# A change to a kernel

A Trainium2 kernel in Tile for eight cores. Each change is traced through the code before it is run; then its result is given, and at the end why.

## The inputs

From the reference program:

~~~python
kernel_name = 'mk_adj_preln_d1_adj_r2_3937d6'
_drawn_inputs = setup_float32
def setup_float32(seed: int=0):
    np.random.seed(seed)
    _w = jnp.asarray
    def _rec_inputs():
        import jax
        import jax.numpy as jnp
        _gk = jax.random.key(0)
        x = 7.22e-05 + 1 * jax.random.normal(jax.random.fold_in(_gk, 1), (8, 2048, 128), jnp.float32)
        _a = jax.random.bernoulli(jax.random.fold_in(_gk, 2), 0.000976562, (2048, 2048))
        _a = jnp.logical_or(_a, jnp.swapaxes(_a, -1, -2))
        _a = jnp.logical_or(_a, jnp.eye(2048, dtype=bool))
        _af = _a.astype(jnp.float32)
        _af = _af * jax.random.uniform(jax.random.fold_in(_gk, 3), (2048, 2048), jnp.float32, 0.05, 0.119748)
        adj = _af
        return (x, adj)
    x, adj = _rec_inputs()
    def _L0_gnn_setup():
        import jax, jax.numpy as jnp
        import numpy as np
        B, N, F_IN, F_OUT = (8, 2048, 128, 128)
        key = jax.random.key(0)
        k1, k2, k3 = jax.random.split(key, 3)
        H = jax.random.normal(k1, (B, N, F_IN), dtype=jnp.float32)
        W = jax.random.normal(k2, (F_IN, F_OUT), dtype=jnp.float32) * (1.0 / np.sqrt(F_IN))
        A = jax.random.normal(k3, (N, N), dtype=jnp.float32) * (1.414 * np.sqrt(2.0 / (N + N)))
        return {'H': H, 'W': W, 'A': A}
    _L0_gnn_all = _L0_gnn_setup()
    _L0_gnn_in = {k: v for k, v in _L0_gnn_all.items() if k in ('W',)}
    del _L0_gnn_all
    return {'x': x, 'adj': adj, 'L0_gnn_W': _L0_gnn_in['W']}
def setup_float32(seed=0):
    import zlib
    import numpy as np
    out = dict(_drawn_inputs(seed))
    spreads = {}
    factors = {}
    for name, (base, spread) in spreads.items():
        noise = np.random.default_rng([zlib.crc32(name.encode()), seed]).standard_normal(out[name].shape)
        drawn = base * np.exp(spread * noise) if base else spread * noise
        out[name] = jnp.asarray(drawn.astype(out[name].dtype))
    for name, factor in factors.items():
        out[name] = (out[name] * factor).astype(out[name].dtype)
    return out
def setup_inputs():
    return {k: jnp.asarray(v).astype(jnp.bfloat16) for k, v in setup_float32(0).items()}
~~~

## The kernel

This version passes the check below.

~~~python
from concourse import bass, mybir
from concourse.libnrt import ArmIdentity, get_dma_mask_from_physical
from concourse.masks import make_identity
F32 = mybir.dt.float32
BF = mybir.dt.bfloat16
ALU = mybir.AluOpType
ACT = mybir.ActivationFunctionType
AX = mybir.AxisListType
ET = mybir.EngineType
B, N, F = 8, 2048, 128
NR = 8
NB = N // NR
T = 16
EPS = 1e-5
N_ARMS = 512
WARM1 = 20
WARM2 = 12
TINY = 2e-35
def input_shard_spec():
    return {"x": (None, ("core_a", "core_b", "hbm"), None)}
def _chip_of(arm):
    base = arm.logical - arm.logical % 8
    chip = {}
    for k in range(N_ARMS):
        a = ArmIdentity(k, n=N_ARMS)
        if base <= a.logical < base + 8 and a.node_id_4 == arm.node_id_4:
            chip[a.logical - base] = a.pa
    assert len(chip) == 8 and all(p.rid == arm.pa.rid for p in chip.values())
    return chip
def _plan():
    plan = {}
    for k in range(N_ARMS):
        arm = ArmIdentity(k, n=N_ARMS)
        chip = _chip_of(arm)
        masks = {r: get_dma_mask_from_physical(chip[r].phys, chip[0].phys) for r in range(1, NR)}
        plan[arm.logical, arm.node_id_4] = (arm.logical % 8, chip[0], masks)
    return plan
PLAN = _plan()
def kernel(tc, ins, outs):
    nc = tc.nc
    x, adj, W = ins["x"], ins["adj"], ins["L0_gnn_W"]
    out = outs[0]
    from contextlib import ExitStack
    with ExitStack() as st:
        pool = st.enter_context(tc.sbuf_pool(name="sb", bufs=1))
        psa = st.enter_context(tc.psum_pool(name="psa", bufs=6))
        psb = st.enter_context(tc.psum_pool(name="psb", bufs=2))
        tmpp = st.enter_context(tc.sbuf_pool(name="tmpp", bufs=3))
        def bank():
            return psa.tile([128, 512], F32, name="bank")
        def side():
            return psb.tile([128, 512], F32, name="side")
        H = [pool.tile([128, T, F], BF, name=f"H{b}") for b in range(B)]
        G = [pool.tile([128, NR, 2 * F], BF, name=f"G{b}") for b in range(B - 1)]
        O = [pool.tile([128, 2 * F], BF, name=f"O{b}") for b in range(B - 1)]
        G7 = [pool.tile([64, NR, 2 * F], BF, name=f"G7{h}") for h in range(2)]
        O7 = [pool.tile([128, F], BF, name=f"O7{h}") for h in range(2)]
        PA = pool.tile([128, NR, T], F32, name="PA")
        tcc = st.enter_context(
            tc.collective(
                replica_groups=[list(range(8))],
                shared_outs=[h[:] for h in H] + [g[:] for g in G + G7] + [PA[:]],
                sems=20,
            )
        )
        sem_d, sem_lh, sem_lo = tcc.sems[17:20]
        xs = pool.tile([128, B, 2, F], BF, name="xs")
        xf = xs[:].rearrange("p b j f -> p b (j f)")
        xv = x[:, :, :].rearrange("b (p j) f -> p b (j f)", j=2)
        for k in range(2):
            nc.scalar.dma_start(out=xf[:, 2 * k : 2 * k + 2, :], in_=xv[:, 2 * k : 2 * k + 2, :])
        w = pool.tile([F, F], BF, name="w")
        nc.scalar.dma_start(out=w[:], in_=W[:, :])
        p_sp = nc.sync.partition_id()
        p_dve = nc.vector.partition_id()
        acol = pool.tile([128, T, NB], BF, name="acol")
        arow = [pool.tile([128, N], BF, name=f"arow{i}") for i in range(2)]
        acol_src = adj[:, bass.ds(p_sp * NB, NB)].rearrange("(p t) n -> p t n", t=T)
        for i in range(2):
            nc.sync.dma_start(out=arow[i][:], in_=adj[bass.ds(p_sp * NB + 128 * i, 128), :])
        CUTS = tuple(range(0, T + 2, 2))
        for lo, hi in zip(CUTS, CUTS[1:]):
            nc.sync.dma_start(out=acol[:, lo:hi, :], in_=acol_src[:, lo:hi, :])
        nc.sync.dma_start(out=xf[:, 4:8, :], in_=xv[:, 4:8, :])
        st.enter_context(tc.manual_schedule(engines={ET.DVE, ET.PE, ET.Activation, ET.Pool}))
        ident = pool.tile([128, 128], BF, name="ident")
        make_identity(nc, ident[:])
        perm = pool.tile([128, 2, 2, 128], BF, name="perm")
        nc.gpsimd.memset(perm[:], 0.0)
        for j in range(2):
            nc.gpsimd.tensor_copy(
                out=perm[:, :, j, 64 * j : 64 * j + 64], in_=ident[:].rearrange("p (k h) -> p h k", h=2)
            )
        junk = pool.tile([128, 256], BF, name="junk")
        nc.vector.memset(junk[:], 0.0)
        def warm(n, ps):
            for _ in range(n):
                nc.tensor.matmul(ps[:, 0:NB], junk[:, 0:128], junk[:], start=True, stop=True)
        epst = pool.tile([128, 1], F32, name="epst")
        nc.vector.memset(epst[:], EPS)
        tiny = pool.tile([128, 1], F32, name="tiny")
        nc.vector.memset(tiny[:], TINY)
        dummy = pool.tile([128, 1], F32, name="dummy")
        nc.scalar.activation(out=dummy[:], in_=epst[:], func=ACT.Sqrt)
        sel = pool.tile([128, NB], BF, name="sel")
        for j in range(2):
            nc.vector.tensor_copy(
                out=sel[:, 128 * j : 128 * j + 128].rearrange("k (q e) -> k q e", e=8),
                in_=ident[:, bass.ds(p_dve * 16, 16)].unsqueeze(2).to_broadcast([128, 16, 8]),
            )
        neg = pool.tile([128, 8], F32, name="neg")
        nc.vector.tensor_reduce(
            out=neg[:], in_=ident[:].rearrange("p (q e) -> p e q", e=8), axis=AX.X, op=ALU.add, negate=True
        )
        neg7 = pool.tile([128, 4, 2], F32, name="neg7")
        nc.vector.tensor_reduce(
            out=neg7[:], in_=ident[:].rearrange("p (j q e) -> p e j q", j=2, e=4), axis=AX.X, op=ALU.add, negate=True
        )
        x7 = pool.tile([128, 2, F], BF, name="x7")
        hw7 = pool.tile([128, 2, F], BF, name="hw7")
        warm(WARM1, side())
        stt = pool.tile([128, 2 * B, 6], F32, name="stats")
        small = {n: pool.tile([128, 2 * B], F32, name=n) for n in ("mean", "df", "v4", "rs")}
        c = pool.tile([128, B, 2, F], BF, name="c")
        cT = pool.tile([128, B, NB], BF, name="cT")
        hw = pool.tile([128, B, 2, F], BF, name="hw")
        def stats(b, j):
            nc.vector.bn_stats(out=stt[:, 2 * b + j, :], in_=xs[:, b, j, :])
        def moments(b, stage):
            mean, df, v4, _ = [small[n][:, 2 * b : 2 * b + 4] for n in ("mean", "df", "v4", "rs")]
            q = stt[:, 2 * b : 2 * b + 4, :]
            if stage == 0:
                nc.vector.tensor_tensor(out=df, in0=q[:, :, 1], in1=q[:, :, 4], op=ALU.subtract)
                nc.vector.tensor_tensor(out=v4, in0=q[:, :, 2], in1=q[:, :, 5], op=ALU.add)
                nc.vector.tensor_tensor(out=mean, in0=q[:, :, 1], in1=q[:, :, 4], op=ALU.add)
            elif stage == 1:
                nc.vector.tensor_tensor(out=df, in0=df, in1=df, op=ALU.mult)
                nc.vector.tensor_scalar(out=mean, in0=mean, scalar1=-0.5, scalar2=None, op0=ALU.mult)
            elif stage == 3:
                nc.vector.tensor_tensor(out=mean, in0=q[:, :, 1], in1=q[:, :, 4], op=ALU.add)
                nc.vector.tensor_scalar(out=mean, in0=mean, scalar1=-0.5, scalar2=None, op0=ALU.mult)
            else:
                nc.vector.scalar_tensor_tensor(out=v4, in0=v4, scalar=4.0 / F, in1=df, op0=ALU.mult, op1=ALU.add)
        def variance(b):
            df, v4 = [small[n][:, 2 * b : 2 * b + 4] for n in ("df", "v4")]
            q = stt[:, 2 * b : 2 * b + 4, :]
            nc.gpsimd.tensor_tensor(out=df, in0=q[:, :, 1], in1=q[:, :, 4], op=ALU.subtract)
            nc.gpsimd.tensor_tensor(out=v4, in0=q[:, :, 2], in1=q[:, :, 5], op=ALU.add)
            nc.gpsimd.tensor_tensor(out=df, in0=df, in1=df, op=ALU.mult)
            nc.gpsimd.tensor_scalar(out=v4, in0=v4, scalar1=4.0 / F, scalar2=None, op0=ALU.mult)
            nc.gpsimd.tensor_tensor(out=v4, in0=v4, in1=df, op=ALU.add)
        def deviation(b):
            v4 = small["v4"][:, 2 * b : 2 * b + 4]
            nc.scalar.activation(out=v4, in_=v4, func=ACT.Sqrt, bias=epst[:], scale=0.25)
        def inverse(b):
            nc.vector.reciprocal(out=small["rs"][:, 2 * b : 2 * b + 4], in_=small["v4"][:, 2 * b : 2 * b + 4])
        def normalize(b, j, eng):
            k = 2 * b + j
            eng.tensor_scalar(
                out=c[:, b, j, :], in0=xs[:, b, j, :], scalar1=small["mean"][:, k : k + 1],
                scalar2=small["rs"][:, k : k + 1], op0=ALU.add, op1=ALU.mult,
            )
        def center(b, j):
            k = 2 * b + j
            nc.vector.tensor_scalar(
                out=c[:, b, j, :], in0=xs[:, b, j, :], scalar1=small["mean"][:, k : k + 1], scalar2=0.0,
                op0=ALU.add, op1=ALU.max,
            )
        def recenter(b, j, eng):
            k = 2 * b + j
            eng.tensor_scalar(
                out=c[:, b, j, :], in0=xs[:, b, j, :], scalar1=small["mean"][:, k : k + 1], scalar2=1.0, op0=ALU.add,
                op1=ALU.mult,
            )
        def flip(b0):
            ps = side()
            for k in range(4):
                nc.tensor.matmul(
                    ps[:, 128 * k : 128 * k + 128], c[:, b0 + k // 2, k % 2, :], ident[:], start=True, stop=True
                )
            return ps
        def rectify(b, ps, k):
            nc.scalar.activation(
                out=cT[:, b, :], in_=ps[:, NB * k : NB * k + NB], func=ACT.Relu,
            )
        def own(b, j):
            return cT[:, b, 128 * j : 128 * j + 128]
        def times_w(b, ps, k):
            for j in range(2):
                o = NB * k + 128 * j
                nc.tensor.matmul(ps[:, o : o + 128], own(b, j), w[:], start=True, stop=True)
        def scale_hw(b0, ps):
            for k in range(4):
                b, j = b0 + k // 2, k % 2
                rs = small["rs"][:, 2 * b + j : 2 * b + j + 1]
                src = ps[k // 2][:, 128 * j : 128 * j + 128]
                if k < 2:
                    nc.scalar.activation(out=hw[:, b, j, :], in_=src, func=ACT.Copy, scale=rs)
                else:
                    nc.vector.tensor_scalar(out=hw[:, b, j, :], in0=src, scalar1=rs, scalar2=None, op0=ALU.mult)
        def keep_hw(b, ps, k):
            nc.scalar.copy(out=hw[:, b, :, :], in_=ps[:, NB * k : NB * k + NB].rearrange("p (j f) -> p j f", j=2))
        def send_h(b):
            inc = tcc.remote_dma_broadcast_einops(
                H[b][:], hw[:, b, :, :], remote_sem=tcc.sems[b], local_sem=sem_lh,
                repeat="R (q e) j f -> S (R q) (e j) f", sizes={"e": 8, "j": 2},
            )
            tcc.wait_inc(tcc.sems[b], inc, acquire=[H[b][:]])
        S = pool.tile([128, T, NB], BF, name="S")
        P = pool.tile([128, T], F32, name="P")
        PAIRS = [(0, 2), (2, 4), (4, 6), (6, 8), (8, 10), (10, 12), (12, 13), (13, 14), (14, 15), (15, 16)]
        banks = {}
        def rows(i, g):
            lo, hi = PAIRS[g]
            if i == 0:
                banks[g] = side() if g in (6, 7) else bank()
            art = arow[i][:].rearrange("p (m t) -> p m t", t=T)
            for t in range(lo, hi):
                o = NB * (t - lo) + 128 * i
                nc.tensor.matmul(
                    banks[g][:, o : o + 128], art[:, :, t], ident[:], start=(i == 0 and t == lo), stop=False
                )
        def cols(g, act):
            lo, hi = PAIRS[g]
            ps = banks[g]
            nc.tensor.matmul(ps[:, 0 : NB * (hi - lo)], ident[:], acol[:, lo:hi, :], start=False, stop=True)
            for t in range(lo, hi):
                src = ps[:, NB * (t - lo) : NB * (t - lo) + NB].rearrange("k (i j) -> k j i", j=2)
                dst = S[:, t, :].rearrange("k (j i) -> k j i", j=2)
                if act:
                    nc.scalar.activation(out=dst, in_=src, func=ACT.Relu, accum_out=P[:, t : t + 1])
                else:
                    nc.vector.tensor_scalar(
                        out=dst, in0=src, scalar1=0.0, scalar2=0.0, op0=ALU.max, op1=ALU.add,
                        accum_out=P[:, t : t + 1],
                    )
        for b, j in ((0, 0), (0, 1), (1, 0), (1, 1)):
            stats(b, j)
        moments(0, 0)
        stats(2, 0)
        moments(0, 1)
        moments(0, 2)
        deviation(0)
        for b in (0, 1):
            for j in range(2):
                center(b, j)
        inverse(0)
        stats(2, 1)
        stats(3, 0)
        stats(3, 1)
        f0 = flip(0)
        rectify(0, f0, 0)
        rectify(1, f0, 1)
        for g in range(4):
            rows(0, g)
        g01 = [side(), side()]
        for b in range(2):
            times_w(b, g01[b], 0)
        for k in range(3):
            moments(2, k)
        scale_hw(0, g01)
        deviation(2)
        for g in range(4, 6):
            rows(0, g)
        for g in range(3):
            rows(1, g)
        cols(0, False)
        inverse(2)
        for b in (2, 3):
            for j in range(2):
                normalize(b, j, nc.gpsimd)
        send_h(0)
        rows(1, 3)
        cols(1, True)
        for g in range(4, 6):
            rows(1, g)
        cols(2, False)
        for i in range(2):
            rows(i, 6)
        cols(3, True)
        for i in range(2):
            rows(i, 7)
        cols(4, False)
        cols(5, True)
        for i in range(2):
            rows(i, 8)
        cols(6, False)
        cols(7, False)
        for i in range(2):
            rows(i, 9)
        cols(8, True)
        cols(9, False)
        f2 = flip(2)
        rectify(2, f2, 0)
        rectify(3, f2, 1)
        g2 = side()
        spare = bank()
        warm(3, spare)
        times_w(2, g2, 0)
        times_w(3, g2, 1)
        warm(1, spare)
        keep_hw(2, g2, 0)
        keep_hw(3, g2, 1)
        pinc = tcc.remote_dma_broadcast_einops(
            PA[:], P[:], remote_sem=sem_d, local_sem=sem_lh, repeat="R p t -> S p R t",
        )
        tcc.wait_inc(sem_d, pinc, acquire=[PA[:]])
        send_h(1)
        for b, j in ((4, 0), (4, 1), (5, 0), (5, 1)):
            stats(b, j)
        moments(4, 3)
        for j in range(2):
            recenter(4, j, nc.gpsimd)
        send_h(2)
        send_h(3)
        warm(WARM2 - 2, spare)
        dsum = pool.tile([128, T], F32, name="dsum")
        dl = pool.tile([128, T], F32, name="dl")
        PIECES = ((0, 4), (4, T))
        for lo, hi in PIECES:
            nc.vector.tensor_reduce(
                out=dsum[:, lo:hi], in_=PA[:, :, lo:hi].rearrange("p r t -> p t r"), axis=AX.X, op=ALU.add
            )
        for lo, hi in PIECES:
            nc.scalar.activation(out=dsum[:, lo:hi], in_=dsum[:, lo:hi], func=ACT.Sqrt, bias=tiny[:])
        recenter(5, 0, nc.vector)
        recenter(5, 1, nc.vector)
        nc.vector.reciprocal(out=dl[:, 0:4], in_=dsum[:, 0:4])
        y = {}
        def product(b, j, t):
            if t == 0 and j == 0:
                y[b] = bank()
            nc.tensor.matmul(
                y[b][:, F * j : F * j + F], L[t][:, 128 * j : 128 * j + 128], H[b][:, t, :],
                start=(t == 0 and j == 0), stop=(t == T - 1 and j == 1),
            )
        nd = pool.tile([128, 2], F32, name="nd")
        nd7 = pool.tile([128, 2], F32, name="nd7")
        dd = pool.tile([128, 2, T], BF, name="dd")
        def split_degrees():
            nc.vector.tensor_copy(out=dd[:, 0, :], in_=dl[:])
            nc.vector.tensor_tensor(out=dd[:, 1, :], in0=dl[:], in1=dd[:, 0, :], op=ALU.subtract)
        def own_degrees():
            ps = bank()
            rhs = dd[:].rearrange("k a t -> k (a t)")
            nc.tensor.matmul(
                ps[:, 0 : 2 * T], sel[:, 0:128], rhs, start=True, stop=True
            )
            for h in range(2):
                o = 2 * T * (h + 1)
                nc.tensor.matmul(
                    ps[:, o : o + 2 * T], sel[:, h:NB:2], rhs, start=True, stop=True
                )
            pick = pool.tile([128, 2, 2, 8], F32, name="pick")
            for a in range(2):
                nc.vector.tensor_tensor(
                    out=pick[:, :, a, :], in0=ps[:, T * a : T * a + T].rearrange("p (e j) -> p j e", j=2),
                    in1=neg[:].unsqueeze(1).to_broadcast([128, 2, 8]), op=ALU.mult,
                )
            nc.vector.tensor_reduce(out=nd[:], in_=pick[:].rearrange("p j a e -> p j (a e)"), axis=AX.X, op=ALU.add)
            return ps
        def last_degrees(ps):
            pick7 = pool.tile([128, 2, 2, 4, 2], F32, name="pick7")
            for h in range(2):
                o = 2 * T * (h + 1)
                nc.vector.tensor_tensor(
                    out=pick7[:, h],
                    in0=ps[:, o : o + 2 * T].rearrange("p (a e g j) -> p g a e j", a=2, g=2, j=2)[:, h],
                    in1=neg7[:].unsqueeze(1).to_broadcast([128, 2, 4, 2]), op=ALU.mult,
                )
            nc.vector.tensor_reduce(out=nd7[:], in_=pick7[:].rearrange("p h a e j -> p h (a e j)"), axis=AX.X, op=ALU.add)
        def last_hw():
            ps = side()
            for h in range(2):
                for j in range(2):
                    nc.tensor.matmul(
                        ps[:, F * h : F * h + F], perm[:, h, j, :], hw[:, B - 1, j, :], start=(j == 0), stop=(j == 1)
                    )
            return ps
        outv = out[:, :, :].rearrange("b (r p j) f -> b p r (j f)", r=NR, j=2)
        tmps = {}
        def post(b, j):
            if b not in tmps:
                tmps[b] = tmpp.tile([128, 2, F], F32, name="tmp")
            nc.vector.scalar_tensor_tensor(
                out=tmps[b][:, j, :], in0=y[b][:, F * j : F * j + F], scalar=nd[:, j : j + 1], in1=hw[:, b, j, :],
                op0=ALU.mult, op1=ALU.add,
            )
        def close(b, js):
            lo, hi = js
            nc.vector.scalar_tensor_tensor(
                out=O[b][:, F * lo : F * hi], in0=tmps[b][:, lo:hi, :].rearrange("p j f -> p (j f)"), scalar=0.0,
                in1=xf[:, b, F * lo : F * hi], op0=ALU.max, op1=ALU.add,
            )
        def keep(b):
            nc.scalar.dma_start(out=outv[b, :, 0, :], in_=O[b][:])
        def gather(b):
            sem = tcc.sems[B + b]
            for arm in tc.SwitchCoreId([ET.Pool, ET.SP], n=N_ARMS):
                rank, root, masks = PLAN[arm.logical, arm.node_id_4]
                if rank == 0:
                    tcc.wait_inc(sem, sum(m.bit_count() for m in masks.values()), acquire=[G[b][:]])
                    nc.sync.dma_start(out=outv[b, :, 1:, :], in_=G[b][:, 1:, :])
                else:
                    tcc.remote_dma(
                        G[b][:, rank, :], O[b][:], remote_sem=sem, local_sem=sem_lo,
                        pid=root.pnc, routing_id=root.rid, dma_engine_mask=masks[rank],
                    )
        out7 = out[B - 1].rearrange("(r k h j) f -> r h j k f", r=NR, h=2, j=2)
        outg = out[B - 1].rearrange("(r k h j) f -> h k r (j f)", r=NR, h=2, j=2)
        def half(h):
            yh = bank()
            for t in range(T):
                nc.tensor.matmul(
                    yh[:, 0:F], L[t][:, h:NB:2],
                    H[B - 1][:, t, :], start=(t == 0), stop=(t == T - 1),
                )
            return yh
        def finish_half(h, yh):
            tmp = tmpp.tile([128, F], F32, name="tmp7")
            nc.vector.scalar_tensor_tensor(
                out=tmp[:], in0=yh[:, 0:F], scalar=nd7[:, h : h + 1], in1=hw7[:, h, :], op0=ALU.mult, op1=ALU.add,
            )
            nc.vector.scalar_tensor_tensor(
                out=O7[h][:], in0=tmp[:], scalar=0.0, in1=x7[:, h, :], op0=ALU.max, op1=ALU.add,
            )
        def keep_half(h):
            for j in range(2):
                nc.gpsimd.dma_start(out=out7[0, h, j], in_=O7[h][64 * j : 64 * j + 64, :])
        def gather_half(h):
            sem = tcc.sems[2 * B - 1 + h]
            for arm in tc.SwitchCoreId([ET.Pool, ET.SP], n=N_ARMS):
                rank, root, masks = PLAN[arm.logical, arm.node_id_4]
                if rank == 0:
                    tcc.wait_inc(sem, 2 * sum(m.bit_count() for m in masks.values()), acquire=[G7[h][:]])
                    nc.sync.dma_start(out=outg[h, :, 1:, :], in_=G7[h][:, 1:, :])
                else:
                    for j in range(2):
                        tcc.remote_dma(
                            G7[h][:, rank, F * j : F * j + F], O7[h][64 * j : 64 * j + 64, :], remote_sem=sem,
                            local_sem=sem_lo, pid=root.pnc, routing_id=root.rid, dma_engine_mask=masks[rank],
                        )
                    if h == 1:
                        tcc.wait_inc(
                            sem_lo, (B + 3) * masks[rank].bit_count(),
                            acquire_for_writing=[o[:] for o in O + O7], block_collective=True,
                        )
        def finish(b):
            post(b, 0)
            post(b, 1)
            close(b, (0, 2))
        def batch(b):
            for t in range(T):
                for j in range(2):
                    product(b, j, t)
        L = [pool.tile([128, NB], BF, name=f"L{t}") for t in range(T)]
        def scaled_row(t):
            args = dict(in0=S[:, t, :], scalar1=dl[:, t : t + 1], scalar2=None, op0=ALU.mult)
            if t in (3, 6, 9, 13):
                nc.scalar.activation(out=L[t][:], in_=S[:, t, :], func=ACT.Copy, scale=dl[:, t : t + 1])
            elif t in (8, 12):
                nc.gpsimd.tensor_scalar(out=L[t][:], **args)
            else:
                nc.vector.tensor_scalar(out=L[t][:], **args)
        def scaled_hw(b, ps, k):
            for j in range(2):
                nc.scalar.activation(
                    out=hw[:, b, j, :], in_=ps[:, NB * k + F * j : NB * k + F * j + F], func=ACT.Copy,
                    scale=small["rs"][:, 2 * b + j : 2 * b + j + 1],
                )
        variance(4)
        for t in range(T):
            scaled_row(t)
            if t == 0:
                nc.vector.reciprocal(out=dl[:, 4:T], in_=dsum[:, 4:T])
            if t == 12:
                g4 = side()
                for b in (4, 5):
                    times_w(b, g4, b - 4)
            for j in range(2):
                product(0, j, t)
            if t == 0:
                f4 = flip(4)
            if t == 9:
                for b in (4, 5):
                    rectify(b, f4, b - 4)
        deviation(4)
        split_degrees()
        inverse(4)
        for b in (4, 5):
            scaled_hw(b, g4, b - 4)
            send_h(b)
        for b, j in ((6, 0), (6, 1), (7, 0), (7, 1)):
            stats(b, j)
        moments(6, 3)
        for j in range(2):
            recenter(6, j, nc.vector)
            recenter(7, j, nc.gpsimd)
        variance(6)
        deviation(6)
        for t in range(T):
            if t == 2:
                ps_deg = own_degrees()
            if t == 12:
                f6 = flip(6)
                for b in (6, 7):
                    rectify(b, f6, b - 6)
            for j in range(2):
                product(1, j, t)
        post(0, 0)
        post(0, 1)
        close(0, (0, 2))
        inverse(6)
        gather(0)
        last_degrees(ps_deg)
        for t in range(T):
            if t == 1:
                g6 = side()
                for b in (6, 7):
                    times_w(b, g6, b - 6)
                for b in (6, 7):
                    scaled_hw(b, g6, b - 6)
                    send_h(b)
            if t == 12:
                g7 = last_hw()
                nc.scalar.copy(out=hw7[:], in_=g7[:, 0 : 2 * F].rearrange("p (h f) -> p h f", h=2))
            for j in range(2):
                product(2, j, t)
        finish(1)
        keep(0)
        keep(1)
        gather(1)
        for j in range(2):
            nc.scalar.dma_start(
                out=x7[64 * j : 64 * j + 64], in_=x[B - 1].rearrange("(k h j) f -> j k h f", h=2, j=2)[j]
            )
        batch(3)
        finish(2)
        keep(2)
        gather(2)
        for b in range(4, B - 1):
            batch(b)
            finish(b - 1)
            keep(b - 1)
            gather(b - 1)
        y7 = half(0)
        finish(B - 2)
        keep(B - 2)
        gather(B - 2)
        finish_half(0, y7)
        gather_half(0)
        keep_half(0)
        y7 = half(1)
        finish_half(1, y7)
        tcc.wait_inc(
            sem_lh, 9 * nc.gpsimd.remote_dma_broadcast_local_sem_inc,
            acquire_for_writing=[hw[:], P[:]], block_collective=True,
        )
        gather_half(1)
        keep_half(1)
~~~

## The check

Each version is built for the chip and then run in the instruction-level simulator with its race detector on. The run must end, and the outputs must be finite and agree with the reference within bounds. A version can fail by a data race, a semaphore race, a deadlock, NaN or inf, wrong values, a read of memory that it has not written, or a refusal by the build. The simulator fills memory that was never written with NaN and refuses most reads of bytes that still belong to an earlier tile. Tile gives a tile its slot at its first write; tiles of one tag take their slots in the order in which the code first writes them, while other ready work may be reordered; a deadlock over slots is found when the kernel is built. The race detector takes semaphore waits and drains, with what follows from them, as order. Queue order serves between TensorE's matmuls and transposes, except in the row-tile case below; on another engine it does not order a compute instruction's write after an earlier compute instruction's read, whatever the distance. It also counts as data races, when nothing orders them, two engines on one PSUM bank and 32-partition quadrant, reads included; two matmuls from different row tiles of one tiling mode into one bank and quadrant; and two Pool instructions in which different Q7 cores both read or both write the same 16 partitions, the cores being counted from each operand's start partition. A wait on an engine's compute instruction covers its earlier compute instructions. Most reads of SBUF or PSUM bytes last written under another tensor's name are refused, padding included.

## Change 1, to the kernel above

~~~diff
--- before.py
+++ after.py
@@ -300,7 +300,6 @@
         times_w(3, g2, 1)
         warm(1, spare)
         keep_hw(2, g2, 0)
-        keep_hw(3, g2, 1)
         pinc = tcc.remote_dma_broadcast_einops(
             PA[:], P[:], remote_sem=sem_d, local_sem=sem_lh, repeat="R p t -> S p R t",
         )
@@ -312,8 +311,7 @@
         for j in range(2):
             recenter(4, j, nc.gpsimd)
         send_h(2)
-        send_h(3)
-        warm(WARM2 - 2, spare)
+        warm(WARM2 - 3, spare)
         dsum = pool.tile([128, T], F32, name="dsum")
         dl = pool.tile([128, T], F32, name="dl")
         PIECES = ((0, 4), (4, T))
@@ -323,9 +321,11 @@
             )
         for lo, hi in PIECES:
             nc.scalar.activation(out=dsum[:, lo:hi], in_=dsum[:, lo:hi], func=ACT.Sqrt, bias=tiny[:])
+        keep_hw(3, g2, 1)
+        send_h(3)
         recenter(5, 0, nc.vector)
+        nc.vector.reciprocal(out=dl[:, 0:4], in_=dsum[:, 0:4])
         recenter(5, 1, nc.vector)
-        nc.vector.reciprocal(out=dl[:, 0:4], in_=dsum[:, 0:4])
         y = {}
         def product(b, j, t):
             if t == 0 and j == 0:
@@ -337,9 +337,6 @@
         nd = pool.tile([128, 2], F32, name="nd")
         nd7 = pool.tile([128, 2], F32, name="nd7")
         dd = pool.tile([128, 2, T], BF, name="dd")
-        def split_degrees():
-            nc.vector.tensor_copy(out=dd[:, 0, :], in_=dl[:])
-            nc.vector.tensor_tensor(out=dd[:, 1, :], in0=dl[:], in1=dd[:, 0, :], op=ALU.subtract)
         def own_degrees():
             ps = bank()
             rhs = dd[:].rearrange("k a t -> k (a t)")
@@ -456,27 +453,32 @@
         L = [pool.tile([128, NB], BF, name=f"L{t}") for t in range(T)]
         def scaled_row(t):
             args = dict(in0=S[:, t, :], scalar1=dl[:, t : t + 1], scalar2=None, op0=ALU.mult)
-            if t in (3, 6, 9, 13):
+            if t in (3, 6, 9):
                 nc.scalar.activation(out=L[t][:], in_=S[:, t, :], func=ACT.Copy, scale=dl[:, t : t + 1])
-            elif t in (8, 12):
+            elif t == 8:
                 nc.gpsimd.tensor_scalar(out=L[t][:], **args)
             else:
                 nc.vector.tensor_scalar(out=L[t][:], **args)
-        def scaled_hw(b, ps, k):
-            for j in range(2):
-                nc.scalar.activation(
-                    out=hw[:, b, j, :], in_=ps[:, NB * k + F * j : NB * k + F * j + F], func=ACT.Copy,
-                    scale=small["rs"][:, 2 * b + j : 2 * b + j + 1],
-                )
+        def hw_part(b, j, ps, k, act):
+            rs = small["rs"][:, 2 * b + j : 2 * b + j + 1]
+            src = ps[:, F * k : F * k + F]
+            if act:
+                nc.scalar.activation(out=hw[:, b, j, :], in_=src, func=ACT.Copy, scale=rs)
+            else:
+                nc.vector.tensor_scalar(out=hw[:, b, j, :], in0=src, scalar1=rs, scalar2=None, op0=ALU.mult)
         variance(4)
         for t in range(T):
             scaled_row(t)
             if t == 0:
                 nc.vector.reciprocal(out=dl[:, 4:T], in_=dsum[:, 4:T])
-            if t == 12:
+            if t == 6:
+                deviation(4)
+            if t == 11:
                 g4 = side()
                 for b in (4, 5):
                     times_w(b, g4, b - 4)
+                for k in (0, 2, 3):
+                    hw_part(4 + k // 2, k % 2, g4, k, True)
             for j in range(2):
                 product(0, j, t)
             if t == 0:
@@ -484,24 +486,27 @@
             if t == 9:
                 for b in (4, 5):
                     rectify(b, f4, b - 4)
-        deviation(4)
-        split_degrees()
-        inverse(4)
-        for b in (4, 5):
-            scaled_hw(b, g4, b - 4)
-            send_h(b)
+            if t == 10:
+                inverse(4)
+        hw_part(4, 1, g4, 1, False)
+        send_h(4)
         for b, j in ((6, 0), (6, 1), (7, 0), (7, 1)):
             stats(b, j)
+        variance(6)
+        send_h(5)
+        nc.vector.tensor_copy(out=dd[:, 0, :], in_=dl[:])
         moments(6, 3)
+        nc.vector.tensor_tensor(out=dd[:, 1, :], in0=dl[:], in1=dd[:, 0, :], op=ALU.subtract)
         for j in range(2):
             recenter(6, j, nc.vector)
-            recenter(7, j, nc.gpsimd)
-        variance(6)
+            nc.scalar.activation(
+                out=c[:, 7, j, :], in_=xs[:, 7, j, :], func=ACT.Relu, bias=small["mean"][:, 14 + j : 15 + j]
+            )
         deviation(6)
         for t in range(T):
-            if t == 2:
+            if t == 8:
                 ps_deg = own_degrees()
-            if t == 12:
+            if t == 11:
                 f6 = flip(6)
                 for b in (6, 7):
                     rectify(b, f6, b - 6)
@@ -518,22 +523,23 @@
                 g6 = side()
                 for b in (6, 7):
                     times_w(b, g6, b - 6)
-                for b in (6, 7):
-                    scaled_hw(b, g6, b - 6)
-                    send_h(b)
+                for k in range(4):
+                    hw_part(6 + k // 2, k % 2, g6, k, True)
+                send_h(6)
+                send_h(7)
             if t == 12:
                 g7 = last_hw()
                 nc.scalar.copy(out=hw7[:], in_=g7[:, 0 : 2 * F].rearrange("p (h f) -> p h f", h=2))
             for j in range(2):
                 product(2, j, t)
+        for j in range(2):
+            nc.scalar.dma_start(
+                out=x7[64 * j : 64 * j + 64], in_=x[B - 1].rearrange("(k h j) f -> j k h f", h=2, j=2)[j]
+            )
         finish(1)
         keep(0)
         keep(1)
         gather(1)
-        for j in range(2):
-            nc.scalar.dma_start(
-                out=x7[64 * j : 64 * j + 64], in_=x[B - 1].rearrange("(k h j) f -> j k h f", h=2, j=2)[j]
-            )
         batch(3)
         finish(2)
         keep(2)
~~~

### Trace

1. The hunks in order.
   - `keep_hw(3, g2, 1)` and `send_h(3)` move behind the two `dsum` Sqrts (side tile `g2`, `hw[:, 3]`, `sems[3]`). The filler drops to `WARM2 - 3` matmuls.
   - `reciprocal(dl[:, 0:4])` goes between the two `recenter(5, …)`.
   - `split_degrees` is dissolved into two later DVE lines on `dd`.
   - `scaled_row`: rows 12 and 13 go to DVE.
   - `scaled_hw` becomes `hw_part(b, j, ps, k, act)`.
   - `deviation(4)` runs at t = 6, `inverse(4)` at t = 10, and `g4` at t = 11 with three ACT parts. The fourth part runs on DVE after the loop.
   - `variance(6)` goes between `send_h(4)` and `send_h(5)`. `c[:, 7]` comes from an ACT Relu.
   - `own_degrees` runs at t = 8, `flip(6)` at t = 11.
   - Batches 6 and 7 use `hw_part`, then both sends. The `x7` loads move ahead of `finish(1)`.

2. Does the later `keep_hw(3)` close a cycle? On ACT it sits after Sqrt of `dsum`, which needs DVE's reduction of `PA`, which needs every core's `P` broadcast. That broadcast is issued on Pool before `send_h(1)`, and `P` comes from `cols`, all earlier. `send_h(3)` follows the PA send in Pool order. No core's PA send depends on any core's send 3, so the chain points backwards even if `wait_inc` holds Pool in place.

3. Side slots (`bufs=2`). The first-write order is …, f2, g2, f4, g4, f6, g6, g7, unchanged. f4 is first written after the products of t = 0. By then f2's last readers, `rectify(2)` and `rectify(3)`, are earlier in ACT order. g4 at t = 11 needs g2 or f4 free: g2 ends with `keep_hw(3)`, f4 with `rectify(5)` at t = 9, both written earlier. f6 needs one of f4 and g4; f4 has ended. g6 needs g4, which ends with `hw_part(4, 1, g4, 1, False)`, written before the second batch. No slot waits on a later line.

4. Bank slots (`bufs=6`). Order: spare, y0, y1, ps_deg, y2. y1 is opened at t = 0 of batch 1 and ps_deg at t = 8 instead of 2, so the order holds. The pieces before spare end in `cols`. y0 is freed by `post(0, 1)`, which needs `nd` from ps_deg, already written in the loop before. This closes.

5. The `g4` pipeline by hand. Pool's `variance(4)` precedes the loop; ACT takes the root at t = 6 after `scaled_row(6)`. DVE takes `inverse(4)` at the end of t = 10, writing `rs` columns 8 to 11. At t = 11 PE runs `times_w(4, g4, 0)` into columns 0 and 128, and `times_w(5, g4, 1)` into 256 and 384. Its operands `cT[:, 4:6]` came at t = 9. `hw_part` reads `F * k`: k = 0 gives (4,0) at 0, k = 2 gives (5,0) at 256, k = 3 gives (5,1) at 384. The DVE part k = 1 gives (4,1) at 128. Its `rs` index `2 * b + j` agrees: 8, 9, 10, 11. Every element of `hw[:, 4:6]` is written before its send.

6. Can ACT and DVE meet in g4's bank? The ACT parts read columns 0, 256 and 384, and the DVE part column 128 of the same bank, all four quadrants. The Trainium skill's PSUM page says that a read against a read on one bank and quadrant collides too. Nothing in the kernel separates them by hand; `scale_hw` used two banks. Tile, however, tracks accesses by bank and serializes any two engines on one bank of a tile, so DVE waits for ACT's third part. ACT waits in turn only for PE and `inverse(4)`, which is earlier on DVE. PE's writes come first and PE does not touch the bank again before its release. No conflict and no cycle.

7. Pool and the `variance(6)` insertion. `send_h(4)` needs ACT's k = 0 and DVE's k = 1. `variance(6)` needs only the four `stats`, which DVE issues next. `send_h(5)` needs ACT's k = 2 and 3, already earlier. `variance` writes `df` and `v4`, while `moments(6, 3)` writes `mean` columns 12 to 15: disjoint. Both only read `stt`. `deviation(6)` on ACT waits for Pool, and nothing Pool holds there waits for a later ACT line. All operands start at partition 0, so no two Q7 cores share partitions.

8. `c[:, 7]`. The bias is `mean[:, 14 + j]`, matching `2 * 7 + j`, and is written by `moments(6, 3)` on DVE just before. The Trainium skill's ScalarE page gives `func(scale * in + bias)` with a per-partition [128,1] bias from SBUF, so Relu(x − mean) is legal. The value is clipped before the transpose where `rectify` clipped it after; Relu twice is Relu once, and rounding to bf16 keeps the sign. `flip(6)` at t = 11 reads c after both writers.

9. Degrees. `dd[:, 0]` and `dd[:, 1]` are both written after `dl[:, 4:T]` was computed at t = 0, and before `own_degrees`. `moments(6, 3)` between them touches neither. `nd` is produced on DVE before `post(0, 0)`, and `nd7` by `last_degrees` later. `scaled_row(0)` to `(3)` read `dl[:, 0:4]`, whose reciprocal still precedes them. Rows 12 and 13 use the legal DVE form of the other rows.

10. Batches 6 and 7. `rs` columns 12 to 15 come from `inverse(6)`, written before the second batch. `times_w(6, g6, 0)` and `times_w(7, g6, 1)` give the four columns that k = 0 to 3 read, all on ACT. `last_hw` at t = 12 reads `hw[:, 7]` after its writers.

11. Counts and leftovers. Sends remain 0 to 7 plus PA, nine in all, agreeing with `9 * nc.gpsimd.remote_dma_broadcast_local_sem_inc`. Each `sems[b]` still has one send and one wait. `split_degrees` and `scaled_hw` have no callers left. `x7` is now loaded ahead of the keeps; its two halves cover 128 partitions, and its only reader, `finish_half`, is later. The load itself has no data dependency on compute.

12. No fault was found. The riskiest new access is the DVE read of `g4` beside ACT's reads of the same bank; it is closed by Tile's bank-level ordering between engines. The late `keep_hw(3)` closes through the PA send preceding send 3 on every core. The forecast is that the version passes.

Verdict before the run: it passes the check (chance of passing: 88 in 100).

### Result

The version passed the check.

## Why change 1 passed

A near version read memory that it had not written, or went out of bounds:

~~~text
concourse.bass_interp.WorkerFailure: Worker process crashed during simulation: 1 (exit code 1), 2 (exit code 1), 3 (exit code 1), 4 (exit code 1), 5 (exit code 1), 6 (exit code 1), 7 (exit code 1), 8 (exit code 1)
Worker 1 raised RuntimeError: Attempt to read data for sbuf tensor rs_212 (id: 53) accessed memory that's uninitialized
(The other workers' errors are in this exception's `raised`, and on stderr.)
~~~

From that version to this one:

~~~diff
--- before.py
+++ after.py
@@ -487,5 +487,5 @@
                 for b in (4, 5):
                     rectify(b, f4, b - 4)
-            if t == 11:
+            if t == 10:
                 inverse(4)
         hw_part(4, 1, g4, 1, False)
~~~

The near version breaks the change at the new `rs` readers. `for k in (0, 2, 3): hw_part(4 + k // 2, k % 2, g4, k, True)` now sits inside the loop at t = 11, ahead of `product(0, j, t)`. Each part reads `rs` columns 8, 10 and 11 as `scale=rs`, and the only writer of columns 8 to 11 is `inverse(4)`.

The line that keeps it right is `if t == 10:` before `inverse(4)`. That test stands at the end of the loop body, so the reciprocal is written before trip 11 starts, and the readers then depend on it.

The near version had `if t == 11:` there. Its call came at the end of trip 11, after the three `hw_part` calls of the same trip. They read `rs` columns that no earlier instruction had written, and a dependency is drawn only from a write already traced. The message names it: `sbuf tensor rs_212` "accessed memory that's uninitialized". The tensor is named; the columns follow from the code.

The rule comes from the check: a version can fail by a read of memory that it has not written. In the kernel before the change, `inverse(4)` stood after the loop and directly before `scaled_hw`, which protected the same read.

The trace in hindsight. The forecast was right. Step 5 decided it: it placed `inverse(4)` at the end of t = 10 and the parts at t = 11, with `rs` columns 8 to 11 correct. Step 12 ranked another access as riskiest, the DVE read of `g4`; the near version shows that moving `inverse(4)` by one trip is enough to fail.

Step 2's hedge "even if `wait_inc` holds Pool in place" is not needed for the sends: by default it only declares a count and holds no engine. Step 10 is wrong in putting `inverse(6)` before the second batch, if that means the loop of `product(1, j, t)` as in step 3: the call stands after that loop and before the loop of `product(2, j, t)`, which is still ahead of its readers. Recounted and true: nine sends, `F * k` giving 0, 128, 256 and 384, `mean` columns 14 and 15 for batch 7. The pass settles the doubts over the shared `g4` bank and the slots; the chip was not run.

To carry over. When readers of a small statistics tile move into an unrolled loop, compare the trip and the place within the body of the writer with those of the first reader: a writer at the end of the same trip comes too late.
